# A change to a kernel

A Trainium2 kernel in Tile for eight cores. Each change is traced through the code before it is run; then its result is given, and at the end why.

## The inputs

From the reference program:

~~~python
kernel_name = 'mk_adaln_d1_jaxref_r8_f36996'
_drawn_inputs = setup_float32
def setup_float32(seed: int=0):
    np.random.seed(seed)
    _w = jnp.asarray
    def _L0_attn_setup():
        import jax, jax.numpy as jnp
        import numpy as np
        NH = 16
        key = jax.random.key(0)
        ks = jax.random.split(key, 5)
        B, T, D = (2, 256, 256)
        scale = 0.02
        return {'x': jax.random.normal(ks[0], (B, T, D), dtype=jnp.float32), 'Wq': jax.random.normal(ks[1], (D, D), dtype=jnp.float32) * scale, 'Wk': jax.random.normal(ks[2], (D, D), dtype=jnp.float32) * scale, 'Wv': jax.random.normal(ks[3], (D, D), dtype=jnp.float32) * scale, 'Wo': jax.random.normal(ks[4], (D, D), dtype=jnp.float32) * scale}
    _L0_attn_in = _L0_attn_setup()
    def _L0_ffn_setup():
        import jax, jax.numpy as jnp
        import numpy as np
        TOP_K = 2
        key = jax.random.key(0)
        ks = jax.random.split(key, 5)
        B, S, D, F, E = (2, 128, 256, 512, 8)
        scale_in = 1.0 / np.sqrt(D)
        scale_f = 1.0 / np.sqrt(F)
        return {'hidden_states': jax.random.normal(ks[0], (B, S, D), dtype=jnp.float32), 'gate_w': jax.random.normal(ks[1], (D, E), dtype=jnp.float32) * scale_in, 'w1': jax.random.normal(ks[2], (E, D, F), dtype=jnp.float32) * scale_in, 'w3': jax.random.normal(ks[3], (E, D, F), dtype=jnp.float32) * scale_in, 'w2': jax.random.normal(ks[4], (E, F, D), dtype=jnp.float32) * scale_f}
    _L0_ffn_in = _L0_ffn_setup()
    _L0_c = _w((lambda *s: np.random.randn(*s).astype(np.float32) * 0.05)(4, 256))
    _L0_wmod = _w((lambda *s: np.random.randn(*s).astype(np.float32) * 0.05)(256, 6 * 256) * 256 ** (-0.5))
    _d = {'L0_attn_x': _L0_attn_in['x'], 'L0_attn_Wq': _L0_attn_in['Wq'], 'L0_attn_Wk': _L0_attn_in['Wk'], 'L0_attn_Wv': _L0_attn_in['Wv'], 'L0_attn_Wo': _L0_attn_in['Wo'], 'L0_ffn_gate_w': _L0_ffn_in['gate_w'], 'L0_ffn_w1': _L0_ffn_in['w1'], 'L0_ffn_w3': _L0_ffn_in['w3'], 'L0_ffn_w2': _L0_ffn_in['w2'], 'L0_c': _L0_c, 'L0_wmod': _L0_wmod}
    _x0 = _d['L0_attn_x']
    _d['L0_attn_x'] = jax.random.normal(jax.random.fold_in(jax.random.key(0), 1), (4, 512, 256), dtype=_x0.dtype)
    del _x0
    return _d
def setup_float32(seed=0):
    import zlib
    import numpy as np
    out = dict(_drawn_inputs(seed))
    spreads = {}
    factors = {'L0_attn_Wq': 8.0, 'L0_attn_Wk': 8.0, 'L0_attn_Wv': 8.0, 'L0_attn_Wo': 8.0}
    for name, (base, spread) in spreads.items():
        noise = np.random.default_rng([zlib.crc32(name.encode()), seed]).standard_normal(out[name].shape)
        drawn = base * np.exp(spread * noise) if base else spread * noise
        out[name] = jnp.asarray(drawn.astype(out[name].dtype))
    for name, factor in factors.items():
        out[name] = (out[name] * factor).astype(out[name].dtype)
    return out
def setup_inputs():
    return {k: jnp.asarray(v).astype(jnp.bfloat16) for k, v in setup_float32(0).items()}
~~~

## The kernel

This version passes the check below. Lines that stand in the diff are not repeated here, as marked.

~~~python
import numpy as np
import ml_dtypes
import concourse.bass as bass
from concourse import mybir
F32 = mybir.dt.float32
BF16 = mybir.dt.bfloat16
ACT = mybir.ActivationFunctionType
ALU = mybir.AluOpType
AX = mybir.AxisListType
NE = 8
def input_shard_spec():
    return {
        "L0_attn_x": (("core_a", "core_b"), None, None),
        "L0_c": (("core_a", "core_b"), None),
    }
def kernel(tc, ins, outs):
    nc = tc.nc
    x, c = ins["L0_attn_x"], ins["L0_c"]
    wq, wk, wv, wo = (ins["L0_attn_W" + n] for n in "qkvo")
    gw, w1, w3, w2 = (ins["L0_ffn_" + n] for n in ("gate_w", "w1", "w3", "w2"))
    wmod = ins["L0_wmod"]
    out = outs[0]
    p = np.arange(128)
    k32 = np.arange(32)
    cb = np.zeros((128, 456), np.float32)
    cb[:, 0:128] = np.eye(128)
    cb[:, 128:136] = np.arange(8)[None, :]
# ... lines 28 to 41 stand in the diff
        cf[h, :, 0] = 0.25 * even
        cf[h, :, 1] = 0.25 * (1 - even)
        cf[h, :, 2] = h
        cf[h, :, 3] = 1 - h
        cf[h, :, 4] = -30000.0 * (1 - h)
        cf[h, :, 5] = -30000.0 * h
    cft = nc.inline_tensor(cf.reshape(256, 6), name="const_f")
    pid = nc.sync.partition_id()
    h = nc.sync.snap(pid % 2)
# ... lines 51 to 66 stand in the diff
        wm = sb.tile([128, 2, 1536], BF16, name="wm")
        gws = sb.tile([128, 2, 8], BF16, name="gws")
        xr = x[0]
# ... lines 70 to 87 stand in the diff
            b = sb.tile([128, 2, 512], BF16, name=f"w3_{e}")
            d = sb.tile([128, 4, 256], BF16, name=f"w2_{e}")
            nc.sync.dma_start(out=a[:], in_=w1[e].rearrange("(k p) f -> p k f", p=128))
            nc.sync.dma_start(out=b[:], in_=w3[e].rearrange("(k p) f -> p k f", p=128))
            nc.sync.dma_start(out=d[:], in_=w2[e].rearrange("(k p) f -> p k f", p=128))
            w1s.append(a); w3s.append(b); w2s.append(d)
        ident = cbs[:, 0:128]
# ... lines 95 to 100 stand in the diff
        nc.vector.tensor_scalar(th[:], th[:], 0.5, 0.5, ALU.mult, ALU.add)
        nc.vector.tensor_tensor(sc[:], th[:], cT[:], ALU.mult)
        modp = pb([128, 12])
        mod = sb.tile([128, 12], F32, name="mod")
        def mod_cols(js):
            for j in js:
                for k in range(2):
                    nc.tensor.matmul(modp[:, j:j + 1], lhsT=wm[:, k, j * 128:(j + 1) * 128],
                                     rhs=sc[:, k:k + 1], start=(k == 0), stop=(k == 1))
        mod_cols(range(4))
        nc.vector.tensor_copy(mod[:, 0:2], modp[:, 0:2])
        nc.vector.tensor_scalar(mod[:, 2:4], modp[:, 2:4], 1.0, None, ALU.add)
        wT = sb.tile([128, 4, 2, 256], BF16, name="wT")
        def wtrans(w, src):
            t = pb([128, 2, 256], BF16)
            for k in range(2):
# ... lines 117 to 123 stand in the diff
        mhalf = sb.tile([128, 4], F32, name="mhalf")
        nc.gpsimd.memset(mhalf[:], -0.5)
        xn = sb.tile([128, 4, 256], BF16, name="xn")
        hT = sb.tile([128, 2, 512], BF16, name="hT")
        def rstd(dst, var, n):
            t = wkp.tile([128, n], F32, name="rt", tag=f"rt{n}")
            nc.vector.tensor_scalar(t[:], var, 1e-5, None, ALU.add)
            nc.gpsimd.tensor_tensor(dst, t[:], mhalf[:, 0:n], ALU.pow)
        for i in range(4):
            nc.vector.bn_stats(st[:, i, :], xb[:, i, :])
            nc.vector.bn_aggr(mv[:, i, :], st[:, i, :])
# ... lines 135 to 150 stand in the diff
        Vx = sb.tile([128, 2, 272], BF16, name="Vx")
        nc.gpsimd.memset(Va[:], 1.0)
# ... lines 153 to 263 stand in the diff
            nc.vector.tensor_tensor(mm[:, 2], mpd[:, cc, :, 1, :], mpa[:, cc], ALU.max)
            nc.vector.scalar_tensor_tensor(mm[:, 0], mpx[:, cc], cfs[:, 4:5], mpd[:, cc, :, 0, :], ALU.add, ALU.max)
            nc.vector.scalar_tensor_tensor(f(mm[:, 1]), f(mpx[:, cc]), cfs[:, 5:6], f(mm[:, 2]), ALU.add, ALU.max)
            nc.vector.tensor_scalar(f(mm[:, 2]), f(mm[:, 0]), cfs[:, 2:3], None, ALU.mult)
            nc.vector.scalar_tensor_tensor(f(mm[:, 2]), f(mm[:, 1]), cfs[:, 3:4], f(mm[:, 2]), ALU.mult, ALU.add)
            nc.vector.tensor_copy(mt[:, cc, :, :, 0:2], mm[:])
            t = pb([128, 3, 128], BF16)
# ... lines 271 to 337 stand in the diff
        def norm(cc):
            den = wkp.tile([128, 16], F32, name="den", tag="den")
            Ov = Os[cc][:].rearrange("p (s h d) -> p s h d", s=2, h=8)
            dv = den[:].rearrange("p (s h) -> p s h", s=2)
            nc.vector.reciprocal(dv, Ov[:, :, :, 16])
            for sl in range(2):
                nc.vector.tensor_tensor(zz[:, sl, cc * 128:(cc + 1) * 128].rearrange("p (h d) -> p h d", h=8),
                                        Ov[:, sl, :, 0:16], dv[:, sl].unsqueeze(2).to_broadcast([128, 8, 16]), ALU.mult)
        Vf = [Va[:, i].rearrange("p h d -> p (h d)") for i in range(4)]
        x2 = sb.tile([128, 2, 256], F32, name="x2")
        mine = sb.tile([128, 2, 256], BF16, name="mine")
        def finish_attn(s):
            z = zz[:, s]
            zT = wkp.tile([128, 2, 128], BF16, name="zT", tag="zT")
            t = pb([128, 2, 128], BF16)
            for k in range(2):
                nc.tensor.transpose(t[:, k, :], z[:, k * 128:(k + 1) * 128], ident)
            nc.vector.tensor_copy(zT[:], t[:])
            ap = pb([128, 256])
            for k in range(2):
                nc.tensor.matmul(ap[:], lhsT=zT[:, k, :], rhs=wT[:, 3, k, :], start=(k == 0), stop=(k == 1))
            nc.vector.tensor_tensor(x2[:, s, :], ap[:], xb[:, 2 * s, :], ALU.add)
        def ln2_gate(s):
            st2 = wkp.tile([128, 6], F32, name="st2", tag="st2")
            mv2 = wkp.tile([128, 2], F32, name="mv2", tag="mv2")
            rs2 = wkp.tile([128, 1], F32, name="rs2", tag="rs2")
            xn2 = wkp.tile([128, 256], BF16, name="xn2", tag="xn2")
            h2 = wkp.tile([128, 2, 128], BF16, name="h2", tag="h2")
            nc.vector.bn_stats(st2[:], x2[:, s, :])
            nc.vector.bn_aggr(mv2[:], st2[:])
            rstd(rs2[:], mv2[:, 1:2], 1)
            nc.vector.tensor_scalar(xn2[:], x2[:, s, :], mv2[:, 0:1], rs2[:], ALU.subtract, ALU.mult)
            t = pb([128, 2, 128], BF16)
            for k in range(2):
                nc.tensor.transpose(t[:, k, :], xn2[:, k * 128:(k + 1) * 128], ident)
            for k in range(2):
                nc.vector.tensor_scalar(h2[:, k, :], t[:, k, :], mod[:, 8 + k:9 + k], mod[:, 6 + k:7 + k],
                                        ALU.mult, ALU.add)
            lp = pb([128, 8])
            for k in range(2):
                nc.tensor.matmul(lp[:], lhsT=h2[:, k, :], rhs=gws[:, k, :], start=(k == 0), stop=(k == 1))
            lg = wkp.tile([128, 8], F32, name="lg", tag="lg")
            m8 = wkp.tile([128, 8], F32, name="m8", tag="m8")
            i8 = wkp.tile([128, 8], mybir.dt.uint32, name="i8", tag="i8")
            i8f = wkp.tile([128, 8], F32, name="i8f", tag="i8f")
            ex = wkp.tile([128, 8], F32, name="ex", tag="ex")
            dn = wkp.tile([128, 8], F32, name="dn", tag="dn")
            sm = wkp.tile([128, 1], F32, name="sm", tag="sm")
            nm = wkp.tile([128, 1], F32, name="nm", tag="nm")
            oh = wkp.tile([128, 2, 8], BF16, name="oh", tag="oh")
            sel = wkp.tile([128, 8], BF16, name="sel", tag="sel")
            posm = wkp.tile([128, 8], BF16, name="posm", tag="posm")
            cmb = wkp.tile([128, 8], BF16, name="cmb", tag="cmb")
            G = wkp.tile([128, 8, 64], BF16, name="G", tag="G", bufs=2)
            GW = wkp.tile([128, 8, 64], BF16, name="GW", tag="GW", bufs=2)
            nc.vector.tensor_copy(lg[:], lp[:])
            nc.vector.max(m8[:], lg[:])
            nc.vector.max_index(i8[:], m8[:], lg[:])
            nc.vector.tensor_copy(i8f[:], i8[:])
            for j in range(2):
                nc.vector.tensor_scalar(oh[:, j], iota8, i8f[:, j:j + 1], None, ALU.is_equal)
            nc.vector.tensor_tensor(sel[:], oh[:, 0], oh[:, 1], ALU.add)
            pp = pb([128, 8])
            nc.tensor.matmul(pp[:], lhsT=before, rhs=sel[:], start=True, stop=True)
            nc.vector.scalar_tensor_tensor(posm[:], pp[:], 1.0, sel[:], ALU.add, ALU.mult)
            nc.vector.tensor_tensor(G[:], iota64.unsqueeze(1).to_broadcast([128, 8, 64]),
                                    posm[:].unsqueeze(2).to_broadcast([128, 8, 64]), ALU.is_equal)
            nc.vector.tensor_scalar(nm[:], m8[:, 0:1], -0.5, None, ALU.mult)
            nc.scalar.activation(ex[:], m8[:], ACT.Tanh, bias=nm[:], scale=0.5)
            nc.vector.tensor_scalar(dn[:], ex[:], -1.0, 1.0, ALU.mult, ALU.add)
            nc.vector.reciprocal(dn[:], dn[:])
            nc.vector.scalar_tensor_tensor(ex[:], ex[:], 1.0, dn[:], ALU.add, ALU.mult)
            nc.vector.tensor_reduce(sm[:], ex[:], AX.X, ALU.add)
            nc.vector.reciprocal(sm[:], sm[:])
            nc.vector.tensor_scalar(ex[:, 0:2], ex[:, 0:2], sm[:], None, ALU.mult)
            nc.vector.tensor_scalar(cmb[:], oh[:, 0], ex[:, 0:1], None, ALU.mult)
            nc.vector.scalar_tensor_tensor(cmb[:], oh[:, 1], ex[:, 1:2], cmb[:], ALU.mult, ALU.add)
            nc.gpsimd.tensor_tensor(GW[:], G[:], cmb[:].unsqueeze(2).to_broadcast([128, 8, 64]), ALU.mult)
            return xn2, G, GW
        def ffn(s, xn2, G, GW):
            X = wkp.tile([128, 2, 512], BF16, name="X", tag="X", bufs=2)
# ... lines 419 to 429 stand in the diff
            nc.vector.tensor_copy(GT[:], gt[:])
            hids = []
            ys = []
            def down(pr):
                yp = pb([128, 256])
                for f in range(4):
                    for i in range(2):
                        nc.tensor.matmul(yp[64 * i:64 * i + 64, :], lhsT=hids[pr][:, i, f, :],
                                         rhs=w2s[2 * pr + i][:, f, :], start=(f == 0), stop=(f == 3),
                                         tile_position=(0, 64 * i), skip_group_check=True)
                y = wkp.tile([128, 256], BF16, name="y", tag="y", bufs=4)
# ... lines 441 to 458 stand in the diff
            down(3)
            acc = pb([128, 256])
# ... lines 461 to 494 stand in the diff
        r1 = ln2_gate(1)
        ffn(0, *r0)
        ffn(1, *r1)
        every = sb.tile([128, 8, 512], BF16, name="every")
        with tc.collective(replica_groups=[list(range(8))], shared_outs=[every[:]], sems=1) as cc:
            (recv,) = cc.sems
            cc.remote_dma_broadcast_einops(every[:], mine[:].rearrange("p s d -> p (s d)"), remote_sem=recv,
                                           repeat="R p f -> S p R f")
            cc.wait_inc(recv, 16, acquire=[every[:]])
        ev = every[:].rearrange("p (b h) (s d) -> p b h s d", h=2, s=2)
        for hh in range(2):
            for s in range(2):
                r0 = hh * 128 if s == 0 else (3 - hh) * 128
                nc.sync.dma_start(out=out[:, r0:r0 + 128, :].rearrange("b p d -> p b d"), in_=ev[:, :, hh, s, :])
~~~

## The check

Each version is built for the chip and then run in the instruction-level simulator with its race detector on. The run must end, and the outputs must be finite and agree with the reference within bounds. A version can fail by a data race, a semaphore race, a deadlock, NaN or inf, wrong values, a read of memory that it has not written, or a refusal by the build. The simulator fills memory that was never written with NaN and refuses most reads of bytes that still belong to an earlier tile. Tile gives a tile its slot at its first write; tiles of one tag take their slots in the order in which the code first writes them, while other ready work may be reordered; a deadlock over slots is found when the kernel is built. The race detector takes semaphore waits and drains, with what follows from them, as order. Queue order serves between TensorE's matmuls and transposes, except in the row-tile case below; on another engine it does not order a compute instruction's write after an earlier compute instruction's read, whatever the distance. It also counts as data races, when nothing orders them, two engines on one PSUM bank and 32-partition quadrant, reads included; two matmuls from different row tiles of one tiling mode into one bank and quadrant; and two Pool instructions in which different Q7 cores both read or both write the same 16 partitions, the cores being counted from each operand's start partition. A wait on an engine's compute instruction covers its earlier compute instructions. Most reads of SBUF or PSUM bytes last written under another tensor's name are refused, padding included.

## Change 1, to the kernel above

~~~diff
--- before.py
+++ after.py
@@ -28,14 +28,19 @@
     cb[:, 136:264] = (p[:, None] < p[None, :])
     cb[:, 264:328] = np.arange(1, 65)[None, :]
     cbt = nc.inline_tensor(cb.astype(ml_dtypes.bfloat16), name="const_bf")
-    ce = np.zeros((32, 14, 128), np.float32)
+    ce = np.zeros((32, 11, 128), np.float32)
     for g in range(4):
         ce[:, g, :] = (p[None, :] == 32 * g + k32[:, None])
-        ce[:, 4 + g, :] = np.where(p[None, :] > 32 * g + k32[:, None], -30000.0, 0.0)
-        ce[:, 8 + g, :] = np.where(p[None, :] < 32 * g + k32[:, None], -30000.0, 0.0)
-    ce[0, 12, :] = -1.0
-    ce[1, 13, :] = -1.0
-    cet = nc.inline_tensor(np.tile(ce.reshape(32, 14 * 128), (4, 1)).astype(ml_dtypes.bfloat16), name="const_mask")
+        ce[g, 4, :] = (p // 32 == g)
+        ce[g, 5, :] = np.where(p >= 32 * (g + 1), -30000.0, 0.0)
+    ce[:, 6, 0:32] = np.where(k32[None, :] > k32[:, None], -30000.0, 0.0)
+    ce[:, 6, 32:64] = np.where(k32[None, :] < k32[:, None], -30000.0, 0.0)
+    for par in range(2):
+        ce[par, 7 + par, :] = -1.0
+        ce[par, 9 + par, :] = -1.0
+        for g in range(1, 4):
+            ce[2 + g, 9 + par, :] = (p // 32 == g)
+    cet = nc.inline_tensor(np.tile(ce.reshape(32, 11 * 128), (4, 1)).astype(ml_dtypes.bfloat16), name="const_mask")
     cf = np.zeros((2, 128, 6), np.float32)
     even = ((p // 16) % 2 == 0).astype(np.float32)
     for h in range(2):
@@ -51,16 +56,16 @@
     with (
         tc.sbuf_pool(name="sb", bufs=1) as sb,
         tc.sbuf_pool(name="wk", bufs=3) as wkp,
-        tc.psum_pool(name="psA", bufs=3) as psA,
+        tc.psum_pool(name="psA", bufs=6) as psA,
         tc.psum_pool(name="psB", bufs=2) as psB,
     ):
-        def pa(dt=F32, n=1024):
+        def pa(dt=F32, n=512):
             return psA.tile([128, n], dt, name="pa", tag="a")
         def pb(shape, dt=F32):
             return psB.tile(shape, dt, name="pb", tag="b")
         xb = sb.tile([128, 4, 256], BF16, name="xb")
         cbs = sb.tile([128, 456], BF16, name="cbs")
-        ces = sb.tile([128, 14, 128], BF16, name="ces")
+        ces = sb.tile([128, 11, 128], BF16, name="ces")
         cfs = sb.tile([128, 6], F32, name="cfs")
         wn = sb.tile([128, 4, 2, 256], BF16, name="wn")
         cT = sb.tile([128, 2], BF16, name="cT")
@@ -70,18 +75,18 @@
         offs = [h * 128, (1 - h) * 128, (3 - h) * 128, (2 - 2 * h) * 128]
         for i in range(4):
             nc.sync.dma_start(out=xb[:, i, :], in_=xr[bass.ds(offs[i], 128), :])
-        nc.gpsimd.dma_start(out=cT[:], in_=c[0, :].rearrange("(k p) -> p k", p=128))
-        nc.scalar.dma_start(out=cbs[:], in_=cbt[:, :])
+        wmr = wmod.rearrange("(k p) n -> p k n", p=128)
+        nc.scalar.dma_start(out=cT[:], in_=c[0, :].rearrange("(k p) -> p k", p=128))
         nc.scalar.dma_start(out=wn[:, 1], in_=wk.rearrange("(k p) i -> p k i", p=128))
         nc.scalar.dma_start(out=wn[:, 0], in_=wq.rearrange("(k p) i -> p k i", p=128))
+        nc.gpsimd.dma_start(out=cbs[:], in_=cbt[:, :])
+        nc.scalar.dma_start(out=wm[:, :, 0:512], in_=wmr[:, :, 0:512])
         nc.sync.dma_start(out=cfs[:], in_=cft[bass.ds(h * 128, 128), :])
-        wmr = wmod.rearrange("(k p) n -> p k n", p=128)
-        nc.scalar.dma_start(out=wm[:, :, 0:512], in_=wmr[:, :, 0:512])
-        nc.scalar.dma_start(out=wn[:, 2], in_=wv.rearrange("(k p) i -> p k i", p=128))
-        nc.scalar.dma_start(out=wn[:, 3], in_=wo.rearrange("(k p) i -> p k i", p=128))
+        nc.sync.dma_start(out=ces[:].rearrange("p a b -> p (a b)"), in_=cet[:, :])
+        nc.sync.dma_start(out=wn[:, 2], in_=wv.rearrange("(k p) i -> p k i", p=128))
+        nc.gpsimd.dma_start(out=gws[:], in_=gw.rearrange("(k p) e -> p k e", p=128))
         nc.sync.dma_start(out=wm[:, :, 512:1536], in_=wmr[:, :, 512:1536])
-        nc.scalar.dma_start(out=ces[:].rearrange("p a b -> p (a b)"), in_=cet[:, :])
-        nc.gpsimd.dma_start(out=gws[:], in_=gw.rearrange("(k p) e -> p k e", p=128))
+        nc.sync.dma_start(out=wn[:, 3], in_=wo.rearrange("(k p) i -> p k i", p=128))
         w1s, w3s, w2s = [], [], []
         for e in range(NE):
             a = sb.tile([128, 2, 512], BF16, name=f"w1_{e}")
@@ -95,6 +100,9 @@
         iota8 = cbs[:, 128:136]
         before = cbs[:, 136:264]
         iota64 = cbs[:, 264:328]
+        warm = sb.tile([128, 1], F32, name="warm")
+        nc.gpsimd.memset(warm[:], 0.0)
+        nc.scalar.activation(warm[:], warm[:], ACT.Tanh)
         th = sb.tile([128, 2], F32, name="th")
         sc = sb.tile([128, 2], BF16, name="sc")
         nc.scalar.activation(th[:], cT[:], ACT.Tanh, scale=0.5)
@@ -117,7 +125,7 @@
                 for oc in range(2):
                     nc.tensor.transpose(t[:, k, oc * 128:(oc + 1) * 128],
                                         src[:, oc, k * 128:(k + 1) * 128], ident)
-            nc.vector.tensor_copy(wT[:, w], t[:])
+            nc.scalar.copy(wT[:, w], t[:])
         st = sb.tile([128, 4, 6], F32, name="st")
         mv = sb.tile([128, 4, 2], F32, name="mv")
         rs = sb.tile([128, 4], F32, name="rs")
@@ -135,16 +143,20 @@
         for w in (1, 0):
             wtrans(w, wn[:, w])
         rstd(rs[:], mv[:, :, 1], 4)
-        tp = pa(BF16).rearrange("p (k t) -> p k t", k=2)
+        nmr = sb.tile([128, 4], F32, name="nmr")
+        nc.vector.scalar_tensor_tensor(nmr[:], mv[:, :, 0], -1.0, rs[:], ALU.mult, ALU.mult)
+        tps = [pa(BF16, 512) for _ in range(2)]
         for i in range(4):
-            nc.vector.tensor_scalar(xn[:, i, :], xb[:, i, :], mv[:, i, 0:1], rs[:, i:i + 1],
-                                    ALU.subtract, ALU.mult)
-            for k in range(2):
-                nc.tensor.transpose(tp[:, k, i * 128:(i + 1) * 128], xn[:, i, k * 128:(k + 1) * 128], ident)
-        for k in range(2):
-            nc.vector.tensor_scalar(hT[:, k, :], tp[:, k, :], mod[:, 2 + k:3 + k], mod[:, k:k + 1],
-                                    ALU.mult, ALU.add)
-        wtrans(2, wn[:, 2])
+            if i % 2 == 0:
+                nc.vector.tensor_scalar(xn[:, i, :], xb[:, i, :], mv[:, i, 0:1], rs[:, i:i + 1],
+                                        ALU.subtract, ALU.mult)
+            else:
+                nc.scalar.activation(xn[:, i, :], xb[:, i, :], ACT.Identity, scale=rs[:, i:i + 1],
+                                     bias=nmr[:, i:i + 1])
+            for k in range(2):
+                nc.tensor.transpose(tps[k][:, i * 128:(i + 1) * 128], xn[:, i, k * 128:(k + 1) * 128], ident)
+        nc.vector.tensor_scalar(hT[:, 0, :], tps[0][:], mod[:, 2:3], mod[:, 0:1], ALU.mult, ALU.add)
+        nc.scalar.activation(hT[:, 1, :], tps[1][:], ACT.Identity, scale=mod[:, 3:4], bias=mod[:, 1:2])
         KT = sb.tile([128, 2, 512], BF16, name="KT")
         Qm = sb.tile([128, 2, 2, 3, 128], BF16, name="Qm")
         Va = sb.tile([128, 4, 16, 17], BF16, name="Va")
@@ -153,111 +165,163 @@
         mt = sb.tile([128, 2, 3, 4, 32], BF16, name="mt")
         mT = sb.tile([128, 2, 3, 128], BF16, name="mT")
         nc.gpsimd.memset(mt[:], 0.0)
-        for cc in range(2):
-            kq = pa()
-            kp = kq[:, 0:512]
-            qp = kq[:, 512:768].rearrange("p (s t) -> p s t", s=2)
-            for k in range(2):
-                nc.tensor.matmul(kp, lhsT=wT[:, 1, k, cc * 128:(cc + 1) * 128], rhs=hT[:, k, :],
-                                 start=(k == 0), stop=(k == 1))
+        for g in range(1, 4):
+            nc.gpsimd.memset(mt[0:32 * g, :, :, :, 2 + g], -30000.0)
+        def qkproj(cc):
+            kp = pa()
+            qp = pa()[:, 0:256].rearrange("p (s t) -> p s t", s=2)
             for k in range(2):
                 nc.tensor.matmul(qp, lhsT=wT[:, 0, k, cc * 128:(cc + 1) * 128],
                                  rhs=hT[:, k, :].rearrange("p (a b t) -> p a b t", a=2, b=2)[:, :, 0],
                                  start=(k == 0), stop=(k == 1))
-            nc.scalar.copy(KT[:, cc], kp)
-            for par in range(2):
-                nc.vector.tensor_scalar(Qm[:, par, cc, 0:2, :], qp, cfs[:, par:par + 1], None, ALU.mult)
+            nc.vector.tensor_scalar(Qm[:, 0, cc, 0:2, :], qp, cfs[:, 0:1], None, ALU.mult)
+            nc.scalar.activation(Qm[:, 1, cc, 0:2, :], qp, ACT.Copy, scale=cfs[:, 1:2])
+            for k in range(2):
+                nc.tensor.matmul(kp[:], lhsT=wT[:, 1, k, cc * 128:(cc + 1) * 128], rhs=hT[:, k, :],
+                                 start=(k == 0), stop=(k == 1))
+            nc.scalar.copy(KT[:, cc], kp[:])
             Qc = Qm[:, :, cc]
-            nc.vector.tensor_scalar(Qc[:, :, 2], Qc[:, :, 0], cfs[:, 2:3], None, ALU.mult)
+            nc.gpsimd.tensor_scalar(Qc[:, :, 2], Qc[:, :, 0], cfs[:, 2:3], None, ALU.mult)
             nc.vector.scalar_tensor_tensor(Qc[:, :, 2], Qc[:, :, 1], cfs[:, 3:4], Qc[:, :, 2], ALU.mult, ALU.add)
         def vproj():
-            vp = pa().rearrange("p (b o) -> p b o", b=4)
-            for i in range(4):
-                for k in range(2):
-                    nc.tensor.matmul(vp[:, i, :], lhsT=hT[:, k, i * 128:(i + 1) * 128], rhs=wT[:, 2, k, :],
-                                     start=(k == 0), stop=(k == 1))
-            nc.scalar.copy(Va[:, :, :, 0:16], vp.rearrange("p b (h d) -> p b h d", h=16))
+            wtrans(2, wn[:, 2])
+            for b2 in range(2):
+                vp = pa().rearrange("p (b o) -> p b o", b=2)
+                for i in range(2):
+                    for k in range(2):
+                        t0 = (2 * b2 + i) * 128
+                        nc.tensor.matmul(vp[:, i, :], lhsT=hT[:, k, t0:t0 + 128], rhs=wT[:, 2, k, :],
+                                         start=(k == 0), stop=(k == 1), skip_group_check=True)
+                nc.scalar.copy(Va[:, 2 * b2:2 * b2 + 2, :, 0:16], vp.rearrange("p b (h d) -> p b h d", h=16))
             for sl in range(2):
                 nc.gpsimd.tensor_scalar(Vx[:, sl, :], Va[:, 3].rearrange("p h d -> p (h d)"),
                                         cfs[:, 2 + sl:3 + sl], None, ALU.mult)
-        modp2 = pb([128, 12])
-        for j in range(4, 10):
-            for k in range(2):
-                nc.tensor.matmul(modp2[:, j:j + 1], lhsT=wm[:, k, j * 128:(j + 1) * 128],
-                                 rhs=sc[:, k:k + 1], start=(k == 0), stop=(k == 1))
-        nc.vector.tensor_copy(mod[:, 6:8], modp2[:, 6:8])
-        nc.vector.tensor_scalar(mod[:, 8:10], modp2[:, 8:10], 1.0, None, ALU.add)
         def clamp(dst, src, shape, nm):
             m = sb.tile(shape, F32, name=nm + "m")
             s = sb.tile(shape, F32, name=nm + "s")
             nc.vector.tensor_scalar(m[:], src, -0.25, -1.0, ALU.min, ALU.mult)
             nc.vector.scalar_tensor_tensor(m[:], src, 0.25, m[:], ALU.max, ALU.max)
             nc.vector.tensor_scalar(s[:], src, 0.0, 2.0, ALU.is_ge, ALU.mult)
-            nc.vector.scalar_tensor_tensor(dst, s[:], -1.0, m[:], ALU.add, ALU.mult)
+            nc.gpsimd.scalar_tensor_tensor(dst, s[:], -1.0, m[:], ALU.add, ALU.mult)
         ga = sb.tile([128, 2], F32, name="ga")
-        clamp(ga[:], modp2[:, 4:6], [128, 2], "ga")
+        gb = sb.tile([128, 256], F32, name="gb")
         wog = sb.tile([128, 2, 256], BF16, name="wog")
-        for oc in range(2):
-            nc.vector.tensor_scalar(wog[:, oc, :], wn[:, 3, oc, :], ga[:, oc:oc + 1], None, ALU.mult)
-        wtrans(3, wog[:])
         scb = sb.tile([128, 2, 128], BF16, name="scb")
-        nc.vector.tensor_copy(scb[:], sc[:].unsqueeze(2).to_broadcast([128, 2, 128]))
-        gbp = pb([128, 256])
-        for k in range(2):
-            nc.tensor.matmul(gbp[:], lhsT=scb[:, k, :], rhs=wm[:, k, 1280:1536], start=(k == 0), stop=(k == 1))
-        gb = sb.tile([128, 256], F32, name="gb")
-        clamp(gb[:], gbp[:], [128, 256], "gb")
+        def mod_rest():
+            modp2 = pb([128, 12])
+            for j in range(4, 10):
+                for k in range(2):
+                    nc.tensor.matmul(modp2[:, j:j + 1], lhsT=wm[:, k, j * 128:(j + 1) * 128],
+                                     rhs=sc[:, k:k + 1], start=(k == 0), stop=(k == 1))
+            mr = sb.tile([128, 6], F32, name="mr")
+            nc.scalar.copy(mr[:], modp2[:, 4:10])
+            nc.gpsimd.tensor_copy(mod[:, 6:8], mr[:, 2:4])
+            nc.gpsimd.tensor_scalar(mod[:, 8:10], mr[:, 4:6], 1.0, None, ALU.add)
+            clamp(ga[:], mr[:, 0:2], [128, 2], "ga")
+            for oc in range(2):
+                nc.gpsimd.tensor_scalar(wog[:, oc, :], wn[:, 3, oc, :], ga[:, oc:oc + 1], None, ALU.mult)
+            wtrans(3, wog[:])
+            nc.gpsimd.tensor_copy(scb[:], sc[:].unsqueeze(2).to_broadcast([128, 2, 128]))
+            gbp = pb([128, 256])
+            for k in range(2):
+                nc.tensor.matmul(gbp[:], lhsT=scb[:, k, :], rhs=wm[:, k, 1280:1536], start=(k == 0), stop=(k == 1))
+            gbs = sb.tile([128, 256], F32, name="gbs")
+            nc.scalar.copy(gbs[:], gbp[:])
+            clamp(gb[:], gbs[:], [128, 256], "gb")
         mpa = sb.tile([128, 2, 4, 2], F32, name="mpa")
         mpd = sb.tile([128, 2, 4, 2, 2], F32, name="mpd")
         mpx = sb.tile([128, 2, 4, 2], F32, name="mpx")
         def kblk(r0, cc, kb, n=1):
             return KT[r0:r0 + 32, cc, kb * 128:(kb + n) * 128]
-        def two():
-            return [pa().rearrange("p (j n) -> p j n", j=2) for _ in range(2)]
-        def masks(ss, pass2):
-            for i, g in enumerate((3, 2, 1, 0) if pass2 else range(4)):
-                lo, hi = (0, 32 * g + 32) if pass2 else (32 * g, 128)
-                for rg in range(4):
+        def mmt(r0, o, l, r, st, sp):
+            return lambda: nc.tensor.matmul(o, lhsT=l, rhs=r, start=st, stop=sp, tile_position=(r0, 0),
+                                            skip_group_check=True)
+        def p1(kind, cc, rp):
+            mm = []
+            rgs = (2 * rp, 2 * rp + 1)
+            bk = {rg: pa() for rg in rgs}
+            def score(rg, par, c0, c1, slot, kb, st, sp):
+                r0 = 32 * rg
+                mm.append(mmt(r0, bk[rg][:, c0:c1], Qm[r0:r0 + 32, par, cc, slot, :],
+                              KT[r0:r0 + 32, cc, kb * 128:kb * 128 + c1 - c0], st, sp))
+            if kind == "a":
+                for par in range(2):
+                    for rg in rgs:
+                        score(rg, par, par * 256, par * 256 + 256, 1, 0, par == 0, True)
+            elif kind == "x":
+                for par in range(2):
+                    for rg in rgs:
+                        score(rg, par, par * 128, par * 128 + 128, 2, 3, par == 0, True)
+            else:
+                for rg in rgs:
                     r0 = 32 * rg
-                    o = ss[rg // 2][:, rg % 2].rearrange("p (c t) -> p c t", c=4)[:, :, lo:hi]
-                    m = ces[r0:r0 + 32, (8 if pass2 else 4) + g, lo:hi]
-                    nc.tensor.matmul(o, lhsT=ces[r0:r0 + 32, g, :], rhs=m.unsqueeze(1).to_broadcast([32, 4, hi - lo]),
-                                     start=(i == 0), stop=False, tile_position=(r0, 0), skip_group_check=True)
-        def p1a(cc):
-            ss = two()
+                    mm.append(mmt(r0, bk[rg][:].rearrange("p (c t) -> p c t", c=4), ces[r0:r0 + 32, 4, :],
+                                  ces[r0:r0 + 32, 5, :].unsqueeze(1).to_broadcast([32, 4, 128]), True, False))
+                for g in range(4):
+                    for rg in rgs:
+                        r0 = 32 * rg
+                        o = bk[rg][:].rearrange("p (c t) -> p c t", c=4)[:, :, 32 * g:32 * g + 32]
+                        mm.append(mmt(r0, o, ces[r0:r0 + 32, g, :],
+                                      ces[r0:r0 + 32, 6, 0:32].unsqueeze(1).to_broadcast([32, 4, 32]), False, False))
+                for sl in range(2):
+                    for par in range(2):
+                        for rg in rgs:
+                            c0 = (sl * 2 + par) * 128
+                            score(rg, par, c0, c0 + 128, sl, 2 * sl, False, True)
+            def fin():
+                for rg in rgs:
+                    if kind == "a":
+                        d, n, q = mpa[:, cc, rg], 512, 2
+                    elif kind == "x":
+                        d, n, q = mpx[:, cc, rg], 256, 2
+                    else:
+                        d, n, q = mpd[:, cc, rg].rearrange("p a b -> p (a b)"), 512, 4
+                    nc.vector.tensor_reduce(d, bk[rg][:, 0:n].rearrange("p (q s) -> p q s", q=q), AX.X, ALU.max)
+            return mm, fin
+        Ps = {}
+        def p2(kind, cc, rp):
+            mm = []
+            rgs = (2 * rp, 2 * rp + 1)
+            bk = {rg: pa() for rg in rgs}
+            nb = 1 if kind == "x" else 2
+            for b2 in range(nb):
+                for rg in rgs:
+                    r0 = 32 * rg
+                    kb, sl = {"a": (b2, 1), "x": (3, 2), "d": (2 * b2, b2)}[kind]
+                    mm.append(mmt(r0, bk[rg][:, b2 * 256:b2 * 256 + 256], KT[r0:r0 + 32, cc, kb * 128:kb * 128 + 128],
+                                  Qm[r0:r0 + 32, :, cc, sl, :], b2 == 0, False))
+            if kind == "d":
+                for g in range(4):
+                    for rg in rgs:
+                        r0 = 32 * rg
+                        o = bk[rg][:].rearrange("p (c t) -> p c t", c=4)[:, :, 32 * g:32 * g + 32]
+                        mm.append(mmt(r0, o, ces[r0:r0 + 32, g, :],
+                                      ces[r0:r0 + 32, 6, 32:64].unsqueeze(1).to_broadcast([32, 4, 32]), False, False))
             for par in range(2):
-                for rg in range(4):
+                for rg in rgs:
                     r0 = 32 * rg
-                    nc.tensor.matmul(ss[rg // 2][:, rg % 2, par * 256:(par + 1) * 256],
-                                     lhsT=Qm[r0:r0 + 32, par, cc, 1, :], rhs=kblk(r0, cc, 0, 2),
-                                     start=(par == 0), stop=True, tile_position=(r0, 0), skip_group_check=True)
-            for i in range(2):
-                nc.vector.tensor_reduce(mpa[:, cc, 2 * i:2 * i + 2], ss[i].rearrange("p j (q s) -> p j q s", q=2),
-                                        AX.X, ALU.max)
-        def p1d(cc):
-            ss = two()
-            masks(ss, False)
-            for sl in range(2):
-                for par in range(2):
-                    for rg in range(4):
-                        r0 = 32 * rg
-                        nc.tensor.matmul(ss[rg // 2][:, rg % 2, (sl * 2 + par) * 128:(sl * 2 + par + 1) * 128],
-                                         lhsT=Qm[r0:r0 + 32, par, cc, sl, :], rhs=kblk(r0, cc, 2 * sl),
-                                         start=False, stop=True, tile_position=(r0, 0), skip_group_check=True)
-            for i in range(2):
-                nc.vector.tensor_reduce(mpd[:, cc, 2 * i:2 * i + 2].rearrange("p a b c -> p a (b c)"),
-                                        ss[i].rearrange("p j (q s) -> p j q s", q=4), AX.X, ALU.max)
-        def p1x(cc):
-            ss = two()
-            for par in range(2):
-                for rg in range(4):
-                    r0 = 32 * rg
-                    nc.tensor.matmul(ss[rg // 2][:, rg % 2, par * 128:(par + 1) * 128],
-                                     lhsT=Qm[r0:r0 + 32, par, cc, 2, :], rhs=kblk(r0, cc, 3),
-                                     start=(par == 0), stop=True, tile_position=(r0, 0), skip_group_check=True)
-            for i in range(2):
-                nc.vector.tensor_reduce(mpx[:, cc, 2 * i:2 * i + 2],
-                                        ss[i][:, :, 0:256].rearrange("p j (q s) -> p j q s", q=2), AX.X, ALU.max)
+                    o = bk[rg][:, 0:nb * 256].rearrange("p (a b t) -> p a b t", a=nb, b=2)[:, :, par]
+                    if kind == "d":
+                        l, r = ces[r0:r0 + 32, 9 + par, :], mT[r0:r0 + 32, cc, 0:2, :]
+                    elif kind == "a":
+                        l, r = ces[r0:r0 + 32, 7 + par, :], mT[r0:r0 + 32, cc, 1, :].unsqueeze(1).to_broadcast([32, 2, 128])
+                    else:
+                        l, r = ces[r0:r0 + 32, 7 + par, :], mT[r0:r0 + 32, cc, 2:3, :]
+                    mm.append(mmt(r0, o, l, r, False, True))
+            def fin():
+                for rg in rgs:
+                    P = wkp.tile([128, nb * 256], BF16, name="P" + kind, tag="P" + kind, bufs=8)
+                    nc.scalar.activation(P[:], bk[rg][:, 0:nb * 256], ACT.Exp)
+                    Ps[kind, cc, rg] = P
+            return mm, fin
+        def run(*units):
+            n = max(len(u[0]) for u in units)
+            for i in range(n):
+                for u in units:
+                    for m in u[0][i * len(u[0]) // n:(i + 1) * len(u[0]) // n]:
+                        m()
+            for u in units:
+                u[1]()
         def combine(cc):
             mm = wkp.tile([128, 3, 4, 2], F32, name="mm", tag="mm")
             f = lambda t: t.rearrange("p a b -> p (a b)")
@@ -271,67 +335,14 @@
             for sl in range(3):
                 nc.tensor.transpose(t[:, sl], mt[:, cc, sl].rearrange("p g x -> p (g x)"), ident)
             nc.scalar.copy(mT[:, cc], t[:])
-        def exps(ss, n, tag):
-            Ps = []
-            for s in ss:
-                P = wkp.tile([128, 2, n], BF16, name="P" + tag, tag="P" + tag, bufs=4)
-                nc.scalar.activation(P[:], s[:, :, 0:n], ACT.Exp)
-                Ps.append(P)
-            return Ps
-        def p2a(cc):
-            ss = two()
-            for kb in range(2):
-                for rg in range(4):
-                    r0 = 32 * rg
-                    nc.tensor.matmul(ss[rg // 2][:, rg % 2, kb * 256:(kb + 1) * 256], lhsT=kblk(r0, cc, kb),
-                                     rhs=Qm[r0:r0 + 32, :, cc, 1, :], start=(kb == 0), stop=False,
-                                     tile_position=(r0, 0), skip_group_check=True)
-            for par in range(2):
-                for rg in range(4):
-                    r0 = 32 * rg
-                    o = ss[rg // 2][:, rg % 2].rearrange("p (a b t) -> p a b t", a=2, b=2)[:, :, par]
-                    nc.tensor.matmul(o, lhsT=ces[r0:r0 + 32, 12 + par, :],
-                                     rhs=mT[r0:r0 + 32, cc, 1, :].unsqueeze(1).to_broadcast([32, 2, 128]),
-                                     start=False, stop=True, tile_position=(r0, 0), skip_group_check=True)
-            return exps(ss, 512, "a")
-        def p2d(cc):
-            ss = two()
-            masks(ss, True)
-            for sl in range(2):
-                for rg in range(4):
-                    r0 = 32 * rg
-                    nc.tensor.matmul(ss[rg // 2][:, rg % 2, sl * 256:(sl + 1) * 256], lhsT=kblk(r0, cc, 2 * sl),
-                                     rhs=Qm[r0:r0 + 32, :, cc, sl, :], start=False, stop=False,
-                                     tile_position=(r0, 0), skip_group_check=True)
-            for par in range(2):
-                for rg in range(4):
-                    r0 = 32 * rg
-                    o = ss[rg // 2][:, rg % 2].rearrange("p (a b t) -> p a b t", a=2, b=2)[:, :, par]
-                    nc.tensor.matmul(o, lhsT=ces[r0:r0 + 32, 12 + par, :], rhs=mT[r0:r0 + 32, cc, 0:2, :],
-                                     start=False, stop=True, tile_position=(r0, 0), skip_group_check=True)
-            return exps(ss, 512, "a")
-        def p2x(cc):
-            ss = two()
-            for rg in range(4):
-                r0 = 32 * rg
-                nc.tensor.matmul(ss[rg // 2][:, rg % 2, 0:256], lhsT=kblk(r0, cc, 3),
-                                 rhs=Qm[r0:r0 + 32, :, cc, 2, :], start=True, stop=False,
-                                 tile_position=(r0, 0), skip_group_check=True)
-            for par in range(2):
-                for rg in range(4):
-                    r0 = 32 * rg
-                    nc.tensor.matmul(ss[rg // 2][:, rg % 2, par * 128:(par + 1) * 128], lhsT=ces[r0:r0 + 32, 12 + par, :],
-                                     rhs=mT[r0:r0 + 32, cc, 2, :], start=False, stop=True,
-                                     tile_position=(r0, 0), skip_group_check=True)
-            return exps(ss, 256, "x")
         Os = {}
-        def pv(Ps, cc, col, sl, V, first, last):
+        def pv(kind, cc, col, sl, V, first, last):
             for rg in range(4):
                 for par in range(2):
                     hd = cc * 8 + rg * 2 + par
                     o = sl * 136 + (rg * 2 + par) * 17
                     n0 = (col * 2 + par) * 128
-                    nc.tensor.matmul(Os[cc][:, o:o + 17], lhsT=Ps[rg // 2][:, rg % 2, n0:n0 + 128],
+                    nc.tensor.matmul(Os[cc][:, o:o + 17], lhsT=Ps[kind, cc, rg][:, n0:n0 + 128],
                                      rhs=V[:, hd * 17:(hd + 1) * 17], start=first and rg == 0 and par == 0,
                                      stop=last, skip_group_check=True)
         zz = sb.tile([128, 2, 256], BF16, name="zz")
@@ -419,11 +430,11 @@
             Gf = G[:].rearrange("p e c -> p (e c)")
             GWf = GW[:].rearrange("p e c -> p (e c)")
             GT = wkp.tile([128, 4, 128], BF16, name="GT", tag="GT", bufs=2)
-            xg = pa().rearrange("p (k n) -> p k n", k=2)
-            for k in range(2):
-                nc.tensor.matmul(xg[:, k], lhsT=xn2[:, k * 128:(k + 1) * 128], rhs=Gf, start=True, stop=True)
-            nc.vector.tensor_scalar(X[:, 0], xg[:, 0], mod[:, 8:9], mod[:, 6:7], ALU.mult, ALU.add)
-            nc.scalar.activation(X[:, 1], xg[:, 1], ACT.Identity, scale=mod[:, 9:10], bias=mod[:, 7:8])
+            xg = [pa() for _ in range(2)]
+            for k in range(2):
+                nc.tensor.matmul(xg[k][:], lhsT=xn2[:, k * 128:(k + 1) * 128], rhs=Gf, start=True, stop=True)
+            nc.vector.tensor_scalar(X[:, 0], xg[0][:], mod[:, 8:9], mod[:, 6:7], ALU.mult, ALU.add)
+            nc.scalar.activation(X[:, 1], xg[1][:], ACT.Identity, scale=mod[:, 9:10], bias=mod[:, 7:8])
             gt = pb([128, 4, 128], BF16)
             for pr in range(4):
                 nc.tensor.transpose(gt[:, pr], GWf[:, pr * 128:(pr + 1) * 128], ident)
@@ -441,18 +452,19 @@
                 nc.vector.tensor_tensor(y[:], yp[:], gb[:], ALU.mult)
                 ys.append(y)
             for pr in range(4):
-                gu = pa().rearrange("p (e w f c) -> p e w f c", e=2, w=2, f=4)
+                hid = wkp.tile([128, 2, 4, 64], BF16, name="hid", tag="hid")
                 for i in range(2):
                     e = 2 * pr + i
+                    gu = pa().rearrange("p (w f c) -> p w f c", w=2, f=4)
                     for w, ws in ((0, w1s[e]), (1, w3s[e])):
                         for f in range(4):
                             for k in range(2):
-                                nc.tensor.matmul(gu[:, i, w, f], lhsT=ws[:, k, f * 128:(f + 1) * 128],
-                                                 rhs=X[:, k, e * 64:(e + 1) * 64], start=(k == 0), stop=(k == 1))
-                sg = wkp.tile([128, 2, 4, 64], BF16, name="sg", tag="sg")
-                hid = wkp.tile([128, 2, 4, 64], BF16, name="hid", tag="hid")
-                nc.scalar.activation(sg[:], gu[:, :, 0], ACT.Silu)
-                nc.vector.tensor_tensor(hid[:], gu[:, :, 1], sg[:], ALU.mult)
+                                nc.tensor.matmul(gu[:, w, f], lhsT=ws[:, k, f * 128:(f + 1) * 128],
+                                                 rhs=X[:, k, e * 64:(e + 1) * 64], start=(k == 0), stop=(k == 1),
+                                                 skip_group_check=True)
+                    sg = wkp.tile([128, 4, 64], BF16, name="sg", tag="sg")
+                    nc.scalar.activation(sg[:], gu[:, 0], ACT.Silu)
+                    nc.vector.tensor_tensor(hid[:, i], gu[:, 1], sg[:], ALU.mult)
                 hids.append(hid)
                 if pr >= 1:
                     down(pr - 1)
@@ -461,34 +473,40 @@
             for pr in range(4):
                 nc.tensor.matmul(acc[:], lhsT=GT[:, pr], rhs=ys[pr][:], start=(pr == 0), stop=(pr == 3))
             nc.vector.tensor_tensor(mine[:, s, :], acc[:], x2[:, s, :], ALU.add)
-        p1a(0)
-        p1d(0)
-        p1x(0)
+        qkproj(0)
+        run(p1("a", 0, 0), p1("a", 0, 1))
+        qkproj(1)
+        run(p1("d", 0, 0), p1("d", 0, 1))
+        run(p1("x", 0, 0), p1("x", 0, 1))
         vproj()
         combine(0)
-        P = {}
-        p1a(1)
-        P["a0"] = p2a(0)
-        p1d(1)
-        P["d0"] = p2d(0)
-        p1x(1)
-        P["x0"] = p2x(0)
+        run(p1("a", 1, 0), p2("a", 0, 1))
+        run(p1("a", 1, 1), p2("a", 0, 0))
+        run(p1("d", 1, 0), p2("d", 0, 1))
+        Os[0] = pb([128, 272])
+        pv("a", 0, 0, 1, Vf[0], True, False)
+        pv("a", 0, 1, 1, Vf[1], False, False)
+        run(p1("d", 1, 1), p2("d", 0, 0))
+        run(p1("x", 1, 0), p2("x", 0, 1))
+        run(p1("x", 1, 1), p2("x", 0, 0))
         combine(1)
-        def allpv(cc):
-            Os[cc] = pb([128, 272])
-            a, d, xx = P["a%d" % cc], P["d%d" % cc], P["x%d" % cc]
-            pv(a, cc, 0, 1, Vf[0], True, False)
-            pv(a, cc, 1, 1, Vf[1], False, False)
-            pv(d, cc, 0, 0, Vf[0], False, False)
-            pv(d, cc, 1, 1, Vf[2], False, False)
-            pv(xx, cc, 0, 0, Vx[:, 0, :], False, True)
-            pv(xx, cc, 0, 1, Vx[:, 1, :], False, True)
-            norm(cc)
-        P["d1"] = p2d(1)
-        allpv(0)
-        P["x1"] = p2x(1)
-        P["a1"] = p2a(1)
-        allpv(1)
+        pv("d", 0, 0, 0, Vf[0], False, False)
+        pv("d", 0, 1, 1, Vf[2], False, False)
+        pv("x", 0, 0, 0, Vx[:, 0, :], False, True)
+        pv("x", 0, 0, 1, Vx[:, 1, :], False, True)
+        norm(0)
+        mod_rest()
+        run(p2("a", 1, 0), p2("a", 1, 1))
+        run(p2("d", 1, 0), p2("d", 1, 1))
+        run(p2("x", 1, 0), p2("x", 1, 1))
+        Os[1] = pb([128, 272])
+        pv("a", 1, 0, 1, Vf[0], True, False)
+        pv("a", 1, 1, 1, Vf[1], False, False)
+        pv("d", 1, 0, 0, Vf[0], False, False)
+        pv("d", 1, 1, 1, Vf[2], False, False)
+        pv("x", 1, 0, 0, Vx[:, 0, :], False, True)
+        pv("x", 1, 0, 1, Vx[:, 1, :], False, True)
+        norm(1)
         finish_attn(0)
         r0 = ln2_gate(0)
         finish_attn(1)
~~~

### Trace

**Step 1. Hunks in order.**
- Constants: `ce` goes from 14 to 11 planes. Planes 4, 5 and 6 hold masks, 7 to 8 plain -1 rows, 9 to 10 -1 rows plus group rows.
- Pools: psA changes from 3 two-bank tiles to 6 one-bank tiles; psB stays at 2. `ces` shrinks.
- DMAs of `cT`, `cbs`, `ces`, `wn`, `wm`, `gws` change queue or order.
- `warm` is added; `wtrans` evacuates on ScalarE.
- `nmr`, two `tps` tiles, and half of `xn` and `hT` on ScalarE; `wtrans(2)` moves into `vproj`.
- `mt` gets -30000 columns; `qkproj` and `mod_rest` become functions; `clamp` ends on Pool.
- `p1`, `p2`, `run` replace the pass functions; `Ps` is keyed by kind, cc, rg.
- `ffn`: `xg`, `gu`, `sg` are split per bank.
- The main schedule is reordered.

**Step 2. PSUM space.** `pa` of 512 fp32 is 2048 bytes, one bank. 6 + 2 = 8 banks, exactly PSUM. `pa(BF16, 512)` is 1 KiB and pads to a bank. It fits.

**Step 3. Pass-1 mask.** Does q < t still give -30000? The wide matmul sums over k of `ces[k,4,q] * ces[k,5,t]`. Row k = g gives 1 for q//32 = g and -30000 for t >= 32(g+1); rows 4 to 31 are zero. For q = 40, g = 1: t from 64 on is masked. The diagonal matmul for g = 1 has lhsT 1 at q = 32 + k, so q = 40 selects k = 8, and plane 6 masks local t > 8, that is 41 to 63. Columns 0 to 31 get nothing. Together t > 40 is masked. For g = 3, `p >= 128` is empty, which is right. The copy tiled four times gives each row group the same rows.

**Step 4. Pass-2 mask.** Keys are on partitions, queries on columns. Plane 6, 32:64, masks local t < k inside a group. The other part needs key group > query group. `mt[0:32 * g, :, :, :, 2 + g] = -30000` becomes, after the transpose, row 2+g of each 32-row group for queries below 32g; lhsT `ce[2 + g, 9 + par, :]` is 1 for keys in group g. For key 70 (g = 2, row 4) and query 63: -30000; query 64 gets 0 here and -30000 from the diagonal part (0 < 6). No pair is lost. Are rows 3 to 5 overwritten by `combine`? It copies only to `0:2`. Kinds a and x use planes 7 and 8, whose rows 3 to 5 are zero, so finite -30000 times 0 vanishes.

**Step 5. has_written bits.** The Trainium skill's PSUM page says `first_mm` clears the bank's bits on the written quadrants and that a later matmul overwrites where clear.
- p1 a: par 0 starts and writes 0:256; par 1 with start False finds clear bits on 256:512 and overwrites.
- p1 d: the wide mask starts over all 512 columns, so all later ones add.
- p2 d: b2 = 0 starts, b2 = 1 overwrites 256:512; the masks come after both and add.
- p2 x: one 256-column start, then two adds.
- vproj and `gu`: each pair k = 0, 1 finishes before the next start, and starts leave data in place. `Os[cc]` starts once, at `first and rg == 0 and par == 0`.

**Step 6. Row tiles in one bank.** Could `run` interleave row groups into one bank? `bk = {rg: pa() for rg in rgs}` gives each rg its own bank. In `run(p1("a", 1, 0), p2("a", 0, 1))` the row groups are 0, 1 and 2, 3 in four banks. When a slot passes to another row group, the new first write waits for the reduce or Exp that read the old tile, which itself waited for the old matmuls. Ordered.

**Step 7. Slots.** At most four psA tiles are open in one `run`, and `fin` frees them without needing later tiles. `qkproj` first writes qp, then kp. With 18 and 16 matmuls, slices `i*16//18` end at 16, so none is dropped. Tag b: `Os[0]` stays open from its first pv through `combine(1)`, whose `t` uses the other slot; `mT` is copied and frees it. `norm(0)` precedes `mod_rest`, whose modp2, wtrans tile and gbp pass through two slots. `Os[1]` comes after. No cycle. `Pa` and `Pd` write 8 tiles each with bufs=8, `Px` likewise. `hid` needs two live of three.

**Step 8. Two engines on a bank.** qp is read by VectorE (par 0) and ScalarE (par 1) with no data dependence. That would be a collision if they overlapped. Both accesses are to one tile, and Tile serializes same-bank pairs of two engines within a tensor, reads included. `gu[:, 0]` then `gu[:, 1]` are ordered through `sg`. `tps` and `xg` have one reader engine per bank.

**Step 9. Data before use.** p2 for cc 0 follows `combine(0)`, which follows all six p1 units. `combine(1)` follows a, d, x for both rp of cc 1. pv a of cc 0 follows both p2 a units; pv d and x follow theirs. `vproj` fills `Va` and `Vx` earlier. `mod_rest` writes `mod[:, 6:10]`, `wT[:, 3]` and `gb` before `finish_attn` and `ln2_gate`. `mr` takes modp2 columns 4:10, all written by j = 4..9; its slices 0:2, 2:4, 4:6 match ga, shift, scale.

**Step 10. Shapes.** `o` for x is [128, 1, 128] against `mT[..., 2:3, :]`; for a, [128, 2, 128] against a broadcast. Exp output columns are b2*256 + par*128, equal to pv's `(col * 2 + par) * 128`. `mpd` per rg is four values, q = 4.

**Step 11. New operands.** All Pool operands (`Qc`, `mr`, `wn`, `wog`, `scb`, clamp's m and s among them) are SBUF; PSUM is first copied by ScalarE or VectorE. All start at partition 0, so Q7 cores keep their partitions. ScalarE writes only SBUF. `ACT.Copy` with a pointer scale is a case the Trainium skill allows for scale generally, though it notes special operand handling for Copy. Whether Pool takes `scalar_tensor_tensor` the Trainium skill does not say; this is a residual doubt. `nmr` is -mean·rstd, so Identity yields (x - mean)·rstd.

**Step 12. DMA and space.** The queue changes carry no cast or transpose; `cT` is 256 two-byte pieces, far below 65,535. `warm` is memset before its Tanh. SBUF grows about 8 KiB for `Pd` and 1 KiB for `gbs`, against a printed total well below 208 KiB.

**Step 13. Forecast.** No fault was found. The riskiest new access is the shared qp bank read by two engines, closed by the same-tensor bank serialization; the riskiest arithmetic is the split mask, closed by `ce[2 + g, 9 + par, :]` matching `mt[..., 2 + g]`. What remains is a build refusal of a Pool or Copy form. The version is expected to pass.

Verdict before the run: it passes the check (chance of passing: 83 in 100).

### Result

The version was refused by the build.

~~~text
ValueError: I-658: Engine Pool is invalid for TensorScalarPtr instruction. Must be DVE. A scalar_tensor_tensor runs only on the Vector engine (DVE), and the compiler refuses the program. Use nc.vector.scalar_tensor_tensor
~~~

## Trying a fix

Step 11 left this open as a residual doubt and step 13 counted a build refusal among what remains. I-658 settles it: Pool is invalid for TensorScalarPtr issued as scalar_tensor_tensor. The one such line is the last of clamp, nc.gpsimd.scalar_tensor_tensor(dst, s[:], -1.0, m[:], ALU.add, ALU.mult), which belongs on the Vector engine.

~~~diff
--- before.py
+++ after.py
@@ -203,5 +203,5 @@
             nc.vector.scalar_tensor_tensor(m[:], src, 0.25, m[:], ALU.max, ALU.max)
             nc.vector.tensor_scalar(s[:], src, 0.0, 2.0, ALU.is_ge, ALU.mult)
-            nc.gpsimd.scalar_tensor_tensor(dst, s[:], -1.0, m[:], ALU.add, ALU.mult)
+            nc.vector.scalar_tensor_tensor(dst, s[:], -1.0, m[:], ALU.add, ALU.mult)
         ga = sb.tile([128, 2], F32, name="ga")
         gb = sb.tile([128, 256], F32, name="gb")
~~~

The clamp line returns to the form that the passing kernel had, and no other printed Pool call is a scalar_tensor_tensor. The operands stay in SBUF, start at partition 0 and keep their tiles, so no space or slot count moves. Pool tensor_scalar with a pointer scalar was already used for Vx. The refusal may have hidden a second one, such as ACT.Copy with scale=cfs[:, 1:2], or a race in the new schedule. Chance of passing: 80 in 100.

The patched version deadlocked.

~~~text
concourse.bass_interp.DeadlockException: Deadlock detected!
Tile gbs_674 (needed by I-677, InstTensorScalarPtr from kernel.py::204) is waiting for a slot of tag 'gbs' (without tag= or offset=, a tile's tag is its name) of pool 'sb' (bufs=1); all of that tag's slots are held by gbs_671.
Tile pb_1156 (needed by I-1157, InstMatmult from kernel.py::448) is waiting for a slot of tag 'b' of pool 'psB' (bufs=2); all of that tag's slots are held by pb_1052, pb_1104.
Tile hid_1239 (needed by I-1259, InstTensorTensor from kernel.py::467) is waiting for a slot of tag 'hid' (without tag= or offset=, a tile's tag is its name) of pool 'wk' (bufs=3); all of that tag's slots are held by hid_1063, hid_1115, hid_1198.
[cut]
~~~

### A second try, on top of the first

The Pool refusal is gone; it hid a deadlock already in the change. mod_rest declares a tile named gbs, and clamp(gb[:], gbs[:], [128, 256], "gb") builds its tile s as nm + "s", also gbs. Pool sb has bufs=1, so both share one slot. gbs_671 holds it; clamp's third instruction, I-677, reads gbs_671 and first writes gbs_674. The slot is freed only after that read, so I-677 waits for itself. gb is never finished, and down's y multiply reads gb: yp tiles pb_1052 and pb_1104 stay held, pb_1156 cannot start, and three hid tiles keep hid_1239 waiting. The message is cut after that. The source tile gets a tag of its own; raising the bufs of the whole pool would give every tag of sb more slots.

~~~diff
--- before.py
+++ after.py
@@ -226,5 +226,5 @@
             for k in range(2):
                 nc.tensor.matmul(gbp[:], lhsT=scb[:, k, :], rhs=wm[:, k, 1280:1536], start=(k == 0), stop=(k == 1))
-            gbs = sb.tile([128, 256], F32, name="gbs")
+            gbs = sb.tile([128, 256], F32, name="gbr")
             nc.scalar.copy(gbs[:], gbp[:])
             clamp(gb[:], gbs[:], [128, 256], "gb")
~~~

With the name gbr the source tile and clamp's s take separate slots, so I-677 can write while its input lives, and gb, the yp tiles and hid follow. The ga call makes gam and gas from mr, with no clash. The cost is 1 KiB per partition, with the printed tiles far below the limit. The cut message may hold only knock-on waits, but simulation has not begun, so a race or a wrong value could still be hidden. Chance of passing: 79 in 100.

The patched version passed the check.

The run confirms that the build accepts both one-line repairs and that the rest of change 1 then passes in the simulator; the patched version was not run on a chip. Both faults are cured, not quieted: the refused instruction is gone from Pool, and the raw copy has its own slot. Given up is one part of the change, `clamp`'s last step on Pool.

## Why change 1 failed

The build takes `scalar_tensor_tensor` on the Vector engine only; the rule comes from the message. Before the change, `clamp` issued it on `nc.vector`.

The second rule is that a tile without `tag=` or `offset=` takes its name as its tag, so equal names in a pool of `bufs=1`, with no `bufs=` of their own, share one slot, freed only after the last use of the tile in it. Before the change, `clamp` read `gbp` in PSUM directly, so no SBUF copy could share a name with its `s`.

On a chip. The build refuses this version, so no program exists and nothing reaches a chip.

The trace in hindsight. Step 11 reached the instruction, kept it as a "residual doubt", and step 13 forecast a pass. Neither quoted the `clamp` line nor weighed that every `scalar_tensor_tensor` in the printed passing code is on `nc.vector`, while Pool there has `tensor_tensor`, `tensor_scalar` and `memset`. An engine move of a fused form with no support should have ranked as the main risk.

Step 7's "No cycle" looked at PSUM and `wkp` tags but not at `sb` names, and step 12 counted `gbs` only as 1 KiB. Setting the name in `mod_rest` beside `name=nm + "s"` in `clamp` would have shown the second fault before any run. The patched version names that tile `gbr`.

To carry over. When a change moves an instruction such as `scalar_tensor_tensor` to another engine, find support for that instruction on that engine before trusting legal operand memories. When a change adds an untagged tile, compare its name with the other names and tags in that pool, those that helpers build by concatenation included: equal ones share the `bufs` slots, and no more such tiles than slots may be live at once.
